# A change to a kernel

A Trainium2 kernel in raw Bass. Each change is traced through the code before it is run; then its result is given, and at the end why.

## The inputs

From the reference program:

~~~python
kernel_name = 'mk_hybrid_d1_jaxref_r4_7a97df'
~~~

The reference program's inputs, by name, type and shape:

~~~text
L0_attn_a_x: float32 [8, 512, 256]
L0_attn_a_c_attn_w: float32 [768, 256]
L0_attn_a_c_attn_b: float32 [768]
L0_attn_a_q2l_w: float32 [32, 16]
L0_attn_a_q2l_b: float32 [32]
L0_attn_a_kv2l_w: float32 [32, 16]
L0_attn_a_kv2l_b: float32 [32]
L0_attn_a_l2o_w: float32 [16, 32]
L0_attn_a_l2o_b: float32 [16]
L0_attn_a_wqk_w: float32 [32, 32]
L0_attn_a_wqk_b: float32 [32]
L0_attn_a_cproj_w: float32 [256, 256]
L0_attn_a_cproj_b: float32 [256]
L0_attn_b_gamma: float32 [256]
L0_attn_b_beta: float32 [256]
L0_attn_b_in_w: float32 [256, 1024]
L0_attn_b_conv_w: float32 [512, 4]
L0_attn_b_conv_b: float32 [512]
L0_attn_b_xproj_w: float32 [512, 96]
L0_attn_b_dt_w: float32 [64, 512]
L0_attn_b_dt_b: float32 [512]
L0_attn_b_A_log: float32 [512, 16]
L0_attn_b_D_skip: float32 [512]
L0_attn_b_conv_w_b: float32 [512, 4]
L0_attn_b_conv_b_b: float32 [512]
L0_attn_b_xproj_w_b: float32 [512, 96]
L0_attn_b_dt_w_b: float32 [64, 512]
L0_attn_b_dt_b_b: float32 [512]
L0_attn_b_A_log_b: float32 [512, 16]
L0_attn_b_D_skip_b: float32 [512]
L0_attn_b_merge_w: float32 [1024, 512]
L0_attn_b_out_w: float32 [512, 256]
L0_ffn_w_gate: float32 [704, 256]
L0_ffn_w_up: float32 [704, 256]
L0_ffn_w_down: float32 [256, 704]
~~~

## The kernel

This version passes the check below. Parts that the changes do not touch are left out, as marked.

~~~python
from contextlib import ExitStack
from itertools import chain
import numpy as np
import concourse.bass as bass
from concourse import mybir
from concourse.alu_op_type import AluOpType as ALU
ACT = mybir.ActivationFunctionType
AX = mybir.AxisListType
F32 = mybir.dt.float32
BF16 = mybir.dt.bfloat16
I32 = mybir.dt.int32
P = 128
B, T, C = 8, 512, 256
TT = T // P
CK = C // P
H, HD, L = 16, 16, 32
HPC = P // HD
HL = H * L
MT = HL // P
F = 704
FT = (F + P - 1) // P
FR = F - (FT - 1) * P
FH = F // 2
BLK = 16
# ... lines 25 to 31 stand in the diff
NU = NP * NQ
# ... lines 33 to 39 stand in the diff
NEG = -1e30
MAGIC = 1.5 * 2.0 ** 22
EXPONENT = 0x7F800000
LEAST, MOST = -1e-22, 1e25
TIE = 1.0 - 2.0 ** -22
EXP_SET = "natural_log_exp_and_others"
class Steps:
    def __init__(self, sem, known):
        self.sem, self.known = sem, known
        self.n = 0
        self.names = {}
    def mark(self, *name):
        self.n += 1
        if name:
            self.names[name] = self.n
        return 1
    def at(self, *name):
        return self.known.get(name, 1)
# ... lines 58 to 61 left out
    order, at, ready_t, ready_p = [], {}, {}, {}
# ... lines 63 to 87 left out
STEPS, HEAD_AT = attention_steps()
NS = len(STEPS)
LAST = [HEAD_AT[t, H - 1] for t in range(TT)]
RING = {i: n for n, i in enumerate(i for i in range(NS) if STEPS[i][0] == "S")}
# ... lines 92 to 96 left out
    return i
def earlier(i, n):
    return BY_RING.get(RING[i] - n, -1)
# ... lines 100 to 116 stand in the diff
    if b >= 1:
        stages += ["ffn2"]
    if b + 1 < B:
        stages += ["lat", "att", "ffn1", "early", "late"]
    out = [n for s in stages for n in VISITS[s]]
    assert len(out) <= 2 * NU, len(out)
    return out + [0] * (2 * NU - len(out))
# ... lines 124 to 129 left out
def hybrid_block(nc, known, d, out):
    with ExitStack() as ctx:
# ... lines 132 to 154 left out
        w_in = sb("w_in", [P, CK, 2 * DI])
        w_conv = sb("w_conv", [P, 2, DT, DC])
        b_conv = sb("b_conv", [P, 2, DT])
        w_x = sb("w_x", [P, 2, DT, XD])
        w_dt = sb("w_dt", [DR, 2, DI])
        b_dt = sb("b_dt", [P, 2, DT])
        neg_a = sb("neg_a", [P, 2, DT, DS])
        d_skip = sb("d_skip", [P, 2, DT])
        w_merge = sb("w_merge", [P, 2 * DT, DI])
# ... lines 164 to 180 left out
        def area(*shape, start=None, rows=P):
            if start is not None:
                place[0] = start
            n = int(np.prod(shape))
            a = place[0]
            place[0] += n
            assert place[0] <= ARENA, place[0]
            v = arena[0:rows, a:a + n]
            if len(shape) == 2:
                v = v.rearrange("p (a b) -> p a b", b=shape[1])
            if len(shape) == 3:
                v = v.rearrange("p (a b c) -> p a b c", b=shape[1], c=shape[2])
            return v
        ycat = area(2 * DT, T, start=0)
        soft = area(4, T)
        zt = soft[:, 3]
# ... lines 197 to 200 left out
        xT, xh, xq = area(CK, T), area(TT, C), area(TT, C)
        W = place[0]
        lat = [area(MT, T, start=W), area(MT, T)]
        val = area(TT * C + HD)
        at_cs = place[0]
        cs, sn = area(2, T), area(2, T)
        pr, prT = area(2, T, start=at_cs), area(3, T)
        yT, einv_wide = area(T, start=at_xT), area(T)
        qz = area(MT, 4, P)
        qnx = [area(2 * C, start=W), area(2 * C)]
        sg, hh, qn, qm = area(F), area(F), area(F), area(F)
# ... lines 212 to 222 stand in the diff
        rows_gu = area(2 * F * CK)
        rows_d = area(CK * F)
        qk17, bq17 = area(2, 2 * L, rows=17), area(3 * H, rows=17)
        kv2l_a, l2oT, mt17 = area(17, rows=L), area(HD, rows=L), area(HD, rows=17)
        lob = area(HD, rows=1)
        rep16, heads_of = area(P, rows=HD), area(HPC)
        bd, bdv = [area(HPC, 2 * L), area(HPC, 2 * L)], area(HPC, HD)
        a_log = area(2, DT * DS)
        psum = ctx.enter_context(nc.psum_tensor("banks", [P, 8, T], F32))
        rows_bc = scratch("rows_bc", (B, 2, 2 * DS, T))
        kept_x = scratch("kept_x", (B, P, TT, C))
        kept_zs = scratch("kept_zs", (B, P, DT, T))
        kept_xc = scratch("kept_xc", (B, 2, P, DT, T))
        kept_z = scratch("kept_z", (B, 2, P, DT, T))
        s_fold, s_mid, s_w = sem("fold_weights_loaded"), sem("front_weights_loaded"), sem("weights_loaded")
        s_xin, s_out = sem("x_loaded"), sem("out_stored")
        s_rows = [sem("b_c_rows_stored_0"), sem("b_c_rows_stored_1")]
        s_kept_x, s_kept_zs = sem("residual_stored"), sem("gate_stored")
        s_kept_xc = [sem("xc_stored_0"), sem("xc_stored_1")]
        s_kept_z = [sem("dt_input_stored_0"), sem("dt_input_stored_1")]
        s_x, s_yg = sem("residual_loaded"), sem("gate_loaded")
        s_zt = sem("dt_input_loaded")
# ... lines 245 to 247 left out
        V = Steps(sem("vector_steps"), known.get("V", {}))
        A = Steps(sem("scalar_steps"), known.get("A", {}))
        E = Steps(sem("tensor_steps"), known.get("E", {}))
        G = Steps(sem("gpsimd_steps"), known.get("G", {}))
# ... lines 252 to 306 left out
        def weight_rows(i):
            return rows_gu[:, i * F:i * F + F] if i < 2 * CK else rows_d[:, (i - 2 * CK) * F:(i - 2 * CK) * F + F]
# ... lines 309 to 313 left out
            return (3 + 4 * w + 2 * h + k) % 8
        def unit(K):
            b, k = divmod(K, NU)
# ... lines 317 to 325 stand in the diff
            return (SB[0], SB[1]) if j in (0, 2, 4, 5, 6) else (SB[2], SB[3])
        LAT_AT = (4, 6, 8, 10, 12, 15, 18, 20)
        def prep_bank(m):
            return SB[(2 + m) % 4]
        def dt_bank(m):
            return (SB[0], SB[1], SB[3], SB[2])[m]
# ... lines 332 to 336 left out
        def _(sp):
# ... lines 338 to 342 left out
                sp.dma_start(dst, src, allow_slow_non_contiguous=True).then_inc(s_mid, 16)
            for dst, src in loads:
                sp.dma_start(dst, src, allow_slow_non_contiguous=True).then_inc(s_w, 16)
            def merge(c, n):
                latest = min((c + 2 if n is None else n) - 1, B - 1)
                for v in range(MERGE_N):
                    if v == 0:
                        if c == B - 1:
                            store_out(c - 1)
                            sp.wait_ge(s_out, 16 * c)
                        if latest >= 0:
                            done = 16 * (latest + 1)
                            sp.wait_ge(s_kept_x, done)
                            sp.wait_ge(s_kept_zs, done)
                            for s in range(2):
                                sp.wait_ge(s_kept_xc[s], done)
                                sp.wait_ge(s_kept_z[s], done)
# ... lines 360 to 362 left out
                            sp.dma_start(xin[:, :, :], x_dram[n]).then_inc(s_xin, 16)
                        if c is not None:
                            sp.dma_start(yg, kept_zs[c]).then_inc(s_yg, 16)
                            sp.dma_start(x[:, :, :], kept_x[c]).then_inc(s_x, 16)
                    yield
            def store_out(c):
                sp.wait_ge(V.sem, V.at("ffn_out", c, 1, TT - 1))
                sp.dma_start(out_dram[c], x[:, :, :]).then_inc(s_out, 16)
            def latents(n):
                for v in range(LAT_N):
                    if v == 3 and n >= 2:
                        store_out(n - 2)
                    yield
            def prep(n):
                for v in range(PREP_N):
# ... lines 378 to 396 stand in the diff
                if c is not None:
                    yield from idle(FFN_N)
                if n is not None:
                    yield from latents(n)
                    yield from idle(ATT_N + FFN_N)
                    yield from prep(n)
            def load_z(g):
                b, p = divmod(g, NP)
                s, m = divmod(p, DT)
                if g >= 1:
                    sp.wait_ge(G.sem, G.at("soft_sum", g - 1))
                sp.wait_ge(s_kept_z[s], 16 * (b + 1))
                sp.dma_start(zt, kept_z[b, s, :, m]).then_inc(s_zt, 16)
            def load_xc(g):
                b, p = divmod(g, NP)
                s, m = divmod(p, DT)
                if g >= 2:
                    sp.wait_ge(V.sem, V.at("ycat", g - 2))
# ... lines 415 to 424 left out
            def spread_c(K):
# ... lines 426 to 431 left out
                elif K >= CS:
                    sp.wait_ge(V.sem, V.at("hc", K - CS, 1))
                rows = rows_bc[b, s, DS + 2 * q:DS + 2 * q + 2]
                sp.dma_start(rows_c[K % CS], rows.unsqueeze(0).to_broadcast([P, 2, T])).then_inc(s_c[K % CS], 16)
            drain(beside(None, 0))
            load_z(0)
            load_xc(0)
            for K in range(BS):
                spread_b(K)
            for K in range(CS):
                spread_c(K)
            for K in range(BS, BS + 2):
                spread_b(K)
            load_z(1)
            for b in range(B):
                visits = pace(b)
                side = beside(b - 1 if b >= 1 else None, b + 1 if b + 1 < B else None)
                for k in range(NU):
                    K = b * NU + k
                    g, q = divmod(K, NQ)
                    advance(side, visits[2 * k])
                    if K + BS + 2 < NK:
                        spread_b(K + BS + 2)
                    if K + CS < NK:
                        spread_c(K + CS)
                    if q == 0 and g + 1 < NG:
                        load_xc(g + 1)
                    if q == NQ - 2 and g + 2 < NG:
                        load_z(g + 2)
                    advance(side, visits[2 * k + 1])
            drain(beside(B - 1, None))
            store_out(B - 1)
            sp.wait_ge(s_out, 16 * B)
        @block.vector
        def _(v):
# ... lines 467 to 470 left out
            def scales(amax_, s):
                after(V.n)
                v.tensor_scalar(s, amax_, 1.0 / 6.0, 1e-12, ALU.mult, ALU.max).then_inc(V.sem, V.mark())
# ... lines 474 to 484 left out
            def magic(qm_):
                after(V.n)
                v.tensor_scalar(qm_, qm_, 1.0, MAGIC, ALU.max, ALU.mult).then_inc(V.sem, V.mark())
            def add_magic(qn_, qm_):
                after(V.n)
                v.tensor_tensor(qn_, qn_, qm_, ALU.add).then_inc(V.sem, V.mark())
# ... lines 491 to 495 left out
            def moments(w):
                after(V.n)
                v.tensor_tensor(moment[:, w, 0], stats[:, w, :, 1], stats[:, w, :, 4], ALU.add).then_inc(V.sem, V.mark())
                v.tensor_tensor(moment[:, w, 1], stats[:, w, :, 1], stats[:, w, :, 4], ALU.subtract
                                ).then_inc(V.sem, V.mark())
                v.tensor_tensor(moment[:, w, 2], stats[:, w, :, 2], stats[:, w, :, 5], ALU.add).then_inc(V.sem, V.mark())
                after(V.n)
                v.tensor_scalar(less_mean[:, w], moment[:, w, 0], -0.5, None, ALU.mult).then_inc(V.sem, V.mark())
                v.scalar_tensor_tensor(moment[:, w, 3], moment[:, w, 1], 0.25, moment[:, w, 1], ALU.mult, ALU.mult
                                       ).then_inc(V.sem, V.mark())
            def variance(w, *name):
# ... lines 507 to 510 left out
                v.tensor_scalar(ve[:, w], var[:, w], EPS, None, ALU.add).then_inc(V.sem, V.mark("var", *name))
            def merge(c, n):
                for i in range(MERGE_N):
# ... lines 514 to 523 left out
                    if c is not None:
                        if i in (3, 6, 8, 11):
                            j = (3, 6, 8, 11).index(i)
                            v.wait_ge(E.sem, E.at("merged", c, j))
                            if j == 0:
                                v.wait_ge(s_yg, 16 * (c + 1))
                            v.tensor_tensor(yg[:, j], yg[:, j], psum[:, SB[j]], ALU.mult
                                            ).then_inc(V.sem, V.mark("yg", c, j))
                        if 13 <= i < 13 + TT:
                            t = i - 13
                            v.wait_ge(E.sem, E.at("mamba", c, t))
                            if t == 0:
                                v.wait_ge(s_x, 16 * (c + 1))
# ... lines 537 to 542 left out
            def ffn(b, f):
                for i in range(FFN_N):
# ... lines 545 to 561 left out
                    for t in range(TT):
                        d = i - tile_at(t)
                        if d == 5:
                            v.wait_ge(E.sem, E.at("up", b, f, t))
                            v.wait_ge(A.sem, A.at("silu", b, f, t))
                            v.tensor_tensor(hh.rearrange("p (a b) -> p a b", b=FH),
                                            sg.rearrange("p (a b) -> p a b", b=FH),
                                            psum[:, SB[2]:SB[3] + 1, 0:FH], ALU.mult).then_inc(V.sem, V.mark("h", b, f, t))
# ... lines 570 to 585 left out
                        if d == 18:
                            v.wait_ge(E.sem, E.at("down", b, f, t))
                            v.tensor_tensor(x[:, t], x[:, t], psum[:, SB[4], 0:C], ALU.add
                                            ).then_inc(V.sem, V.mark("ffn_out", b, f, t))
                        if d == 19 and f == 0:
                            v.wait_ge(V.sem, V.at("ffn_out", b, f, t))
                            tile_stats(1, x[:, t], t)
                    yield
            def latents(n):
                for i in range(LAT_N):
                    for j, first in enumerate(LAT_AT):
                        w, m = divmod(j, MT)
                        for r, (to, table) in enumerate(((cs, cos), (sn, sin))):
                            if i == first + 1 + r:
                                v.wait_ge(E.sem, E.at("lat_ps", n, j, r))
                                if j >= 2:
                                    v.wait_ge(G.sem, G.at("lat", n, j - 2))
# ... lines 603 to 607 left out
            def attention(n):
                for i in range(ATT_N):
                    if 0 <= i - 1 < NS:
# ... lines 611 to 618 left out
                        if kind == "T":
                            v.wait_ge(E.sem, E.at("einvT", n, t))
                            v.wait_ge(A.sem, A.at("yT", n, t))
                            v.tensor_tensor(yT, yT, psum[:, bank], ALU.mult).then_inc(V.sem, V.mark("divided", n, t))
                        if kind == "P":
                            v.wait_ge(E.sem, E.at("proj", n, t))
                            if t == 0 and n >= 2:
                                v.wait_ge(s_out, 16 * (n - 1))
# ... lines 627 to 638 left out
            def prep(n):
                for i in range(PREP_N):
# ... lines 641 to 643 left out
                    if i == 2:
                        v.wait_ge(G.sem, G.at("rstd", n, "prep"))
                        v.tensor_tensor(ve3[:, :], rstd[:, 1], rstd[:, 1], ALU.mult).then_inc(V.sem, V.mark())
                        after(V.n)
# ... lines 648 to 668 stand in the diff
                if c is not None:
                    yield from ffn(c, 1)
                if n is not None:
# ... lines 672 to 675 left out
            def make_ycat(g):
# ... lines 677 to 679 left out
                if p == 0 and b >= 1:
                    v.wait_ge(E.sem, E.at("merged", b - 1, DT - 1))
                v.scalar_tensor_tensor(ycat[:, p], xcr[:, g % 2], d_skip[:, s, m:m + 1], psum[:, YB],
                                       ALU.mult, ALU.add).then_inc(V.sem, V.mark("ycat", g))
# ... lines 684 to 693 left out
            v.tensor_scalar(qk17[:, :, L:2 * L:2], qk17[:, :, 1:L:2], -1.0, None, ALU.mult).then_inc(V.sem, V.mark())
# ... lines 695 to 708 left out
            v.tensor_tensor(bdv, psum[:, 2, 0:HD].unsqueeze(1).to_broadcast([P, HPC, HD]),
                            heads_of.unsqueeze(2).to_broadcast([P, HPC, HD]), ALU.mult).then_inc(V.sem, V.mark("bdv"))
# ... lines 711 to 732 left out
            for b in range(B):
                visits = pace(b)
                side = beside(b - 1 if b >= 1 else None, b + 1 if b + 1 < B else None)
                for k in range(NU):
# ... lines 737 to 739 left out
                    for e in range(2):
# ... lines 741 to 746 left out
                        v.tensor_tensor_scan(products if e == 1 and shared(K) else factors, factors, products, 0.0,
                                             ALU.mult, ALU.add).then_inc(V.sem, V.mark("scan", K, e))
# ... lines 749 to 761 left out
        def _(g):
# ... lines 763 to 769 left out
            def merge(c, n):
# ... lines 771 to 800 left out
                                                    ).then_inc(G.sem, G.mark("lat", n, j))
# ... lines 802 to 833 left out
                                                ).then_inc(G.sem, G.mark("residual", n))
# ... lines 835 to 846 left out
                nc.gpsimd.tensor_tensor(soft[:, 1], soft[:, 1], soft[:, 3], ALU.add).then_inc(G.sem, G.mark("soft_sum", p))
# ... lines 848 to 915 left out
        def _(a):
            def copy(dst, src, *name):
                nc.scalar.activation(dst, src, ACT.Copy).then_inc(A.sem, A.mark(*name))
            def normalize(w, src, dst, t, *name):
                nc.scalar.activation(dst[:, t], src[:, t], ACT.Identity, bias=shift[:, w, t:t + 1],
                                     scale=rstd[:, w, t:t + 1]).then_inc(A.sem, A.mark(*name))
            def ffn(b, f):
                for i in range(FFN_N):
# ... lines 924 to 932 left out
                    for t in range(TT):
                        d = i - tile_at(t)
                        if d == 2:
                            a.wait_ge(E.sem, E.at("gate", b, f, t))
                            a.wait_ge(V.sem, V.at("h", b, f, t - 1) if t >= 1 else V.at("grid", b, f, "x", 1))
                            nc.scalar.activation(sg.rearrange("p (a b) -> p a b", b=FH), psum[:, SB[0]:SB[1] + 1, 0:FH],
                                                 ACT.Silu).then_inc(A.sem, A.mark("silu", b, f, t))
# ... lines 940 to 950 left out
            def latents(n):
                for i in range(LAT_N):
# ... lines 953 to 959 left out
                    for first, m in ((15, 0), (15, 1), (18, 2), (18, 3)):
                        if i == first:
                            a.wait_ge(E.sem, E.at("qf_ps", n, m))
                            nc.scalar.activation(lat[0][:, m], psum[:, SB[2 + m % 2]], ACT.Identity, bias=b_qk[:, 0:1],
                                                 scale=SCALE).then_inc(A.sem, A.mark("qf", n, m))
# ... lines 965 to 969 left out
            def attention(n):
                for i in range(ATT_N):
# ... lines 972 to 992 left out
                    for t in range(TT):
                        if i == LAST[t] + 5:
# ... lines 995 to 997 left out
                            copy(einv_wide.rearrange("p (h o) -> p h o", o=L),
                                 einv[:, t * H:t * H + H].unsqueeze(2).to_broadcast([P, H, L]), "einv_wide", n, t)
                        if i == LAST[t] + 6:
                            a.wait_ge(E.sem, E.at("mix", n, LAST[t]))
                            if t >= 1:
                                a.wait_ge(E.sem, E.at("proj", n, t - 1))
                            copy(yT, psum[:, SB[4]], "yT", n, t)
# ... lines 1005 to 1013 stand in the diff
                        for t in range(TT):
                            normalize(1, x, xh, t, "normed2", n, t)
                    if i == 4:
                        a.wait_ge(G.sem, G.at("rstd3", n))
                        a.wait_ge(A.sem, A.at("normed2", n, TT - 1))
                        for t in range(TT):
                            nc.scalar.activation(xq[:, t], xh[:, t], ACT.Copy, scale=rstd3[:, t:t + 1]
                                                 ).then_inc(A.sem, A.mark("normed3", n, t))
                    if i in (6, 7):
                        k = i - 6
                        a.wait_ge(E.sem, E.at("hT_ps", n, k))
                        nc.scalar.activation(xT[:, k], psum[:, SB[k]], ACT.Identity, bias=beta[:, k:k + 1],
                                             scale=gamma[:, k:k + 1]).then_inc(A.sem, A.mark("hT", n, k))
# ... lines 1027 to 1062 stand in the diff
                if c is not None:
                    yield from ffn(c, 1)
                if n is not None:
# ... lines 1066 to 1070 left out
            nc.scalar.activation(b_qk[:, :], b_qk[:, :], ACT.Copy, scale=SCALE).then_inc(A.sem, A.mark())
# ... lines 1072 to 1092 left out
            for k in range(CK):
                for c in range(3):
                    n = min(T, 2 * F - c * T)
                    a.wait_ge(E.sem, E.at("w_gu", k, c))
                    copy(w_gu[:, k, c * T:c * T + n], psum[:, c, 0:n], "w_gu", k, c)
            for c in range(FT):
                M = P if c < FT - 1 else FR
                a.wait_ge(E.sem, E.at("w_down", c // 2))
                copy(w_down[0:M, c], psum[0:M, c // 2, (c % 2) * C:(c % 2) * C + C], "set_up")
            drain(front)
            def soft_in(p):
                b, i = divmod(p, NP)
                s, m = divmod(i, DT)
                a.wait_ge(s_zt, 16 * (p + 1))
                if p >= 1:
                    a.wait_ge(G.sem, G.at("dt", p - 1))
                nc.scalar.activation(soft[:, 0], zt, ACT.Abs, bias=b_dt[:, s, m:m + 1]
                                     ).then_inc(A.sem, A.mark("soft_abs", p))
                nc.scalar.activation(soft[:, 1], zt, ACT.Relu, bias=b_dt[:, s, m:m + 1]
                                     ).then_inc(A.sem, A.mark("soft_relu", p))
            def soft_exp(p):
                a.wait_ge(A.sem, A.at("soft_abs", p))
                nc.scalar.activation(soft[:, 0], soft[:, 0], ACT.Exp, scale=-1.0).then_inc(A.sem, A.mark("soft_exp", p))
                a.wait_ge(A.sem, A.at("soft_exp", p))
                nc.scalar.activation(soft[:, 2], soft[:, 0], ACT.Identity, bias=1.0).then_inc(A.sem, A.mark("soft_one", p))
            def soft_ln(p):
                a.wait_ge(A.sem, A.at("soft_one", p))
                nc.scalar.activation(soft[:, 3], soft[:, 2], ACT.Ln).then_inc(A.sem, A.mark("soft_ln", p))
                a.wait_ge(A.sem, A.at("soft_ln", p))
                nc.scalar.activation(soft[:, 2], soft[:, 2], ACT.Identity, bias=minus_one[:, :]
                                     ).then_inc(A.sem, A.mark("soft_back", p))
            def factors(K, e):
# ... lines 1125 to 1131 left out
                nc.scalar.activation(psum[:, e], dt[:, (K // NQ) % 2], ACT.Exp,
                                     scale=neg_a[:, s, m, 2 * q + e:2 * q + e + 1]).then_inc(A.sem, A.mark("dA", K, e))
# ... lines 1134 to 1156 left out
            drain(beside(B - 1, None))
        @block.tensor
        def _(pe):
            def accumulate(dst, pairs, *name):
                for i, (lhs, rhs) in enumerate(pairs):
                    mm = pe.matmul(dst, lhs, rhs, start=(i == 0), stop=(i == len(pairs) - 1))
                if name:
                    mm.then_inc(E.sem, E.mark(*name))
            def turn(dst, src, *name):
                mm = pe.transpose(dst, src, ident[0:src.shape[0], 0:src.shape[0]])
                if name:
                    mm.then_inc(E.sem, E.mark(*name))
            summing = [False]
            def keep_busy():
                if summing[0]:
                    pe.matmul(psum[:, YB], zerob[:, :], identb[:, :].unsqueeze(1).to_broadcast([P, T // P, P]),
                              start=False, stop=False)
            def merge(c, n):
                for v in range(MERGE_N):
                    if c is not None:
                        for i in range(3 * v, min(3 * v + 3, 2 * DT * DT)):
                            j, k = divmod(i, 2 * DT)
                            if i == 0:
                                pe.wait_ge(V.sem, V.at("ycat", c * NP + NP - 2))
                                pe.wait_ge(A.sem, A.at("zraw", min(c + 1, B - 1), 1, DT - 1))
                                if c == B - 1:
                                    pe.wait_ge(V.sem, V.at("ffn_out", c - 1, 1, TT - 1))
                            if i == 2 * DT - 1:
                                pe.wait_ge(V.sem, V.at("ycat", c * NP + NP - 1))
                            mm = pe.matmul(psum[:, SB[j]], w_merge[:, k, j * P:j * P + P], ycat[:, k],
                                           start=(k == 0), stop=(k == 2 * DT - 1))
                            if k == 2 * DT - 1:
                                mm.then_inc(E.sem, E.mark("merged", c, j))
                        if 12 <= v < 12 + TT:
                            t = v - 12
                            if t == 0:
                                pe.wait_ge(V.sem, V.at("yg", c, DT - 1))
                            accumulate(psum[:, SB[t], 0:C],
                                       [(yg[:, k, t * P:t * P + P], w_out[:, k]) for k in range(DT)], "mamba", c, t)
                    yield
            def ffn(b, f):
                for i in range(FFN_N):
# ... lines 1199 to 1209 left out
                    for t in range(TT):
# ... lines 1211 to 1223 left out
                        if d in (12, 14):
                            half = (d - 12) // 2
                            if d == 12:
# ... lines 1227 to 1229 left out
                                else:
                                    pe.wait_ge(V.sem, V.at("ffn_out", b, f, t - 1))
# ... lines 1232 to 1243 left out
            def latents(n):
                for i in range(LAT_N):
# ... lines 1246 to 1251 left out
                    for j, first in enumerate(LAT_AT):
                        w, m = divmod(j, MT)
                        for r in range(2):
                            if i == first + r:
                                if j == 0 and r == 0:
                                    pe.wait_ge(A.sem, A.at("xT", n, CK - 1))
                                if j == 1 and r == 0 and n >= 2:
                                    pe.wait_ge(V.sem, V.at("ffn_out", n - 2, 1, TT - 1))
# ... lines 1260 to 1270 left out
                            pe.wait_ge(G.sem, G.at("lat", n, m))
# ... lines 1272 to 1285 left out
            def attention(n):
                for i in range(ATT_N):
# ... lines 1288 to 1297 left out
                    if 0 <= i - 5 < NS and STEPS[i - 5][0] == "S" and mixed_with(i - 5) == i - 5:
# ... lines 1299 to 1306 left out
                        for k in range(t + 1):
                            for head, slot, e in mine:
                                r, m = HEADS[head]
                                at, c = k * C + HD * (4 * m + r), e * (t + 1) + k
                                mm = pe.matmul(psum[L * r:L * r + L, SB[4], m * P:m * P + P], val[:, at:at + L],
                                               prT[:, slot, c * P:c * P + P], start=(k == 0), stop=(k == t))
                        mm.then_inc(E.sem, E.mark("mix", n, j))
                    if i < NS:
# ... lines 1315 to 1325 left out
                        if kind == "S":
                            kl = (t + 1) * P
                            if i == 0:
                                pe.wait_ge(G.sem, G.at("lat", n, 2 * MT - 1))
# ... lines 1330 to 1350 left out
            def prep(n):
                for i in range(PREP_N):
                    keep_busy()
                    if i in (5, 6):
                        k = i - 5
                        pe.wait_ge(A.sem, A.at("normed3", n, TT - 1))
# ... lines 1357 to 1381 stand in the diff
                if c is not None:
                    yield from ffn(c, 1)
# ... lines 1384 to 1388 left out
            def state_sum(K):
                g, q = divmod(K, NQ)
                if q == 0 and g >= 1:
                    pe.wait_ge(V.sem, V.at("ycat", g - 1))
# ... lines 1393 to 1395 left out
                for e in range(last + 1):
# ... lines 1397 to 1400 left out
                    mm = pe.matmul(psum[:, YB], ident[:, :], dBu[K % SLOTS][:, e],
                                   start=(q == 0 and e == 0), stop=(q == NQ - 1 and e == last))
                mm.then_inc(E.sem, E.mark("summed", K))
# ... lines 1404 to 1440 left out
            pe.wait_ge(G.sem, G.at("wq", 2 * CK - 1))
# ... lines 1442 to 1448 left out
            pe.wait_ge(G.sem, G.at("wq", 3 * CK - 1))
            for c in range(FT):
                M = P if c < FT - 1 else FR
                if c % 2 == 0:
                    pe.wait_ge(A.sem, A.at("w_gu", CK - 1, c // 2))
# ... lines 1454 to 1459 left out
            for b in range(B):
                visits = pace(b)
                side = beside(b - 1 if b >= 1 else None, b + 1 if b + 1 < B else None)
                for k in range(NU):
                    K = b * NU + k
                    if K >= 1:
                        state_sum(K - 1)
                    advance(side, visits[2 * k])
                    advance(side, visits[2 * k + 1])
            state_sum(NK - 1)
            drain(beside(B - 1, None))
        return {"V": V.table(), "A": A.table(), "E": E.table(), "G": G.table()}
def constants():
    bf16 = mybir.dt.np(BF16)
# ... lines 1474 to 1507 left out
~~~

## The check

Each version is built for the chip and then run in the instruction-level simulator with its race detector on. The run must end, and the outputs must be finite and agree with the reference within bounds. A version can fail by a data race, a semaphore race, a deadlock, NaN or inf, wrong values, a read of memory that it has not written, or a refusal by the build. The simulator fills memory that was never written with NaN and refuses most reads of bytes that still belong to an earlier tile.

## Change 1, to the kernel above

~~~diff
--- before.py
+++ after.py
@@ -25,7 +25,6 @@
 DI, DS, DC, DR = 512, 16, 4, 64
 DT = DI // P
 PAD = DC - 1
-TP = T + 2 * PAD
 XD = DR + 2 * DS
 EPS = 1e-5
 NP, NQ = 2 * DT, DS // 2
@@ -33,7 +32,7 @@
 NK = B * NU
 NG = B * NP
 SLOTS, BS, CS = 4, 2, 3
-ADDED, SHARED = range(21, 43), ()
+ADDED, SHARED = range(21, 43), tuple(range(15, NU, 2))
 YB = 2
 SB = (3, 4, 5, 6, 7)
 SCALE = float(L) ** -0.5
@@ -100,17 +99,17 @@
 def mixed_with(i):
     kind, t, o, n = STEPS[i]
     return i if n > 1 or o % 2 else i + 1
-MERGE_N, FFN_N, LAT_N, ATT_N, PREP_N = 18, 53, 26, NS + 3, 32
-PREP_EARLY = 25
+MERGE_N, FFN_N, LAT_N, ATT_N, PREP_N = 18, 53, 26, NS + 3, 27
+PREP_EARLY = 20
 VISITS = {
-    "merge": (1, 1, 0, 3, 2, 0, 2, 3, 3, 3),
-    "ffn2": (1, 1, 4, 6, 8, 6, 3, 0, 5, 4, 4, 3, 6, 2),
-    "lat": (4, 0, 0, 5, 0, 1, 1, 2, 1, 1, 5, 0, 2, 3, 0, 1),
-    "att": (0, 3, 2, 0, 2, 0, 2, 0, 4, 0, 3, 0, 2, 1, 0, 1, 2, 1, 1, 2, 2, 2,
-            0, 0, 5, 0, 4, 0, 3, 0, 1, 2, 1, 0, 4, 1, 2, 2, 0, 3, 4, 0, 0, 3),
-    "ffn1": (2, 10, 10, 1, 7, 8, 0, 7, 4, 2, 2),
-    "early": (4, 2, 0, 1, 0, 1, 3, 0, 5, 4, 0, 1, 3, 1),
-    "late": (0, 1, 0, 0, 0, 2, 0, 0, 1, 0, 2, 0, 0, 0, 0, 0, 0, 1, 0),
+    "merge": (1, 5, 4, 0, 1, 0, 1, 0, 1, 5),
+    "ffn2": (2, 4, 0, 6, 0, 11, 2, 6, 3, 4, 3, 4, 3, 5),
+    "lat": (1, 2, 2, 2, 1, 0, 3, 2, 4, 2, 0, 2, 0, 5, 0),
+    "att": (0, 2, 2, 1, 1, 1, 2, 1, 0, 3, 1, 0, 2, 1, 4, 4, 1, 0, 0, 2, 1, 1,
+            0, 3, 0, 2, 0, 4, 1, 1, 2, 1, 3, 1, 0, 4, 1, 2, 3, 0, 1, 3, 0, 0, 3),
+    "ffn1": (5, 2, 7, 9, 2, 5, 3, 4, 2, 6, 5, 3),
+    "early": (4, 2, 2, 1, 1, 1, 1, 1, 1, 1, 1, 1, 1, 1, 1),
+    "late": (1, 0, 1, 0, 1, 0, 1, 0, 1, 0, 1, 0, 1),
 }
 def pace(b):
     stages = ["merge"]
@@ -212,11 +211,11 @@
         qmx = sg[:, 0:2 * C]
         hq = area(2, F)
         hqT = area(2, FT, P)
-        xs = area(DT, TP, start=W)
+        zraw = [area(DT, T, start=W)]
         xc = [area(DT, T), arena[:, at_xT + CK * T:W].rearrange("p (a b) -> p a b", b=T)]
         xds = [area(T, rows=XD), area(T, rows=XD)]
         zs = area(DT, T)
-        zraw = zs
+        zraw += [zs]
         yg = arena[:, W:W + DT * T].rearrange("p (a b) -> p a b", b=T)
         qn_w, qm_w = [area(F, start=0), area(F)], [area(F), area(F)]
         wat = area(3 * CK, C)
@@ -317,9 +316,9 @@
             p, q = divmod(k, NQ)
             return b, p, q, p // DT, p % DT
         def added(K):
-            return K % NU in ADDED
+            return K < NK - NU and K % NU in ADDED
         def shared(K):
-            return K % NU in SHARED
+            return K >= NK - NU and K % NU in SHARED
         def tile_at(t):
             return 9 + 8 * t
         def lat_banks(j):
@@ -378,19 +377,19 @@
                     if v == 6:
                         sp.wait_ge(G.sem, G.at("residual", n))
                         sp.dma_start(kept_x[n], x[:, :, :]).then_inc(s_kept_x, 16)
-                    if v == 17:
+                    if v == 20:
                         sp.wait_ge(A.sem, A.at("z", n, DT - 1))
                         sp.dma_start(kept_zs[n], zs).then_inc(s_kept_zs, 16)
-                    for s, first in ((0, 19), (1, 25)):
-                        if v == first:
+                    for s, at_xc, at_rows, at_z in ((0, 16, 18, 23), (1, 20, 23, 26)):
+                        if v == at_xc:
                             sp.wait_ge(A.sem, A.at("xc", n, s, DT - 1))
                             sp.dma_start(kept_xc[n, s], xc[s]).then_inc(s_kept_xc[s], 16)
-                        if v == first + 2:
+                        if v == at_rows:
                             sp.wait_ge(A.sem, A.at("xds", n, s))
                             sp.dma_start(rows_bc[n, s], xds[s][DR:XD]).then_inc(s_rows[s], 16)
-                        if v == first + 5:
+                        if v == at_z:
                             sp.wait_ge(A.sem, A.at("zraw", n, s, DT - 1))
-                            sp.dma_start(kept_z[n, s], zraw).then_inc(s_kept_z[s], 16)
+                            sp.dma_start(kept_z[n, s], zraw[s]).then_inc(s_kept_z[s], 16)
                     yield
             def beside(c, n):
                 yield from merge(c, n)
@@ -648,21 +647,19 @@
                         v.tensor_tensor(ve3[:, :], ve3[:, :], var[:, 1], ALU.mult).then_inc(V.sem, V.mark())
                         after(V.n)
                         v.tensor_scalar(ve3[:, :], ve3[:, :], EPS, None, ALU.add).then_inc(V.sem, V.mark("var3", n))
-                    if i == 4:
-                        v.memset(xs[:, :, 0:PAD], 0.0).then_inc(V.sem, V.mark())
-                        v.memset(xs[:, :, PAD + T:TP], 0.0).then_inc(V.sem, V.mark("padded", n))
-                    for s, first in ((0, 11), (1, 17)):
-                        if first <= i < first + 6:
-                            half, k = divmod(i - first, DC - 1)
-                            k += 1
-                            o = k if s == 0 else 2 * PAD - k
-                            for m in (2 * half, 2 * half + 1):
-                                if k == 1:
+                    for s, first in ((0, 10), (1, 14)):
+                        if first <= i < first + DT:
+                            m = i - first
+                            for k in range(PAD):
+                                if k == 0:
                                     v.wait_ge(A.sem, A.at("tap", n, s, m))
                                 else:
                                     v.wait_ge(V.sem, V.at("conv", n, s, m, k - 1))
-                                v.scalar_tensor_tensor(xc[s][:, m], xs[:, m, o:o + T], w_conv[:, s, m, k:k + 1], xc[s][:, m],
-                                                       ALU.mult, ALU.add).then_inc(V.sem, V.mark("conv", n, s, m, k))
+                                late, early = slice(PAD - k, T), slice(0, T - PAD + k)
+                                to, at = (late, early) if s == 0 else (early, late)
+                                v.scalar_tensor_tensor(xc[s][:, m, to], psum[:, prep_bank(m), at], w_conv[:, s, m, k:k + 1],
+                                                       xc[s][:, m, to], ALU.mult, ALU.add
+                                                       ).then_inc(V.sem, V.mark("conv", n, s, m, k))
                     yield
             def beside(c, n):
                 yield from merge(c, n)
@@ -1005,9 +1002,12 @@
                     yield
             def prep(n):
                 def tap(s, m):
-                    o = 0 if s == 0 else 2 * PAD
-                    nc.scalar.activation(xc[s][:, m], xs[:, m, o:o + T], ACT.Identity, bias=b_conv[:, s, m:m + 1],
-                                         scale=w_conv[:, s, m, 0:1]).then_inc(A.sem, A.mark("tap", n, s, m))
+                    nc.scalar.activation(xc[s][:, m], psum[:, prep_bank(m)], ACT.Identity, bias=b_conv[:, s, m:m + 1],
+                                         scale=w_conv[:, s, m, PAD:DC]).then_inc(A.sem, A.mark("tap", n, s, m))
+                def activate(s):
+                    for m in range(DT):
+                        a.wait_ge(V.sem, V.at("conv", n, s, m, PAD - 1))
+                        nc.scalar.activation(xc[s][:, m], xc[s][:, m], ACT.Silu).then_inc(A.sem, A.mark("xc", n, s, m))
                 for i in range(PREP_N):
                     if i == 2:
                         a.wait_ge(G.sem, G.at("shift", n, "prep"))
@@ -1027,36 +1027,31 @@
                     if 9 <= i < 9 + DT:
                         m = i - 9
                         a.wait_ge(E.sem, E.at("xs_ps", n, m))
-                        copy(xs[:, m, PAD:PAD + T], psum[:, prep_bank(m)], "xs", n, m)
-                        a.wait_ge(V.sem, V.at("padded", n))
-                        a.wait_ge(A.sem, A.at("xs", n, m))
                         tap(0, m)
-                    if i == 16:
+                        if m == 0:
+                            a.wait_ge(G.sem, G.at("residual", n))
+                        tap(1, m)
+                    if i == 15:
+                        activate(0)
+                        nc.scalar.preload_act_table_set(EXP_SET)
+                    if i == 19:
                         for j in range(DT):
                             a.wait_ge(E.sem, E.at("z_ps", n, j))
                             nc.scalar.activation(zs[:, j], psum[:, prep_bank(j)], ACT.Silu).then_inc(A.sem, A.mark("z", n, j))
+                        activate(1)
                         nc.scalar.preload_act_table_set(EXP_SET)
-                    for s, first in ((0, 18), (1, 24)):
-                        if i == first:
-                            for m in range(DT):
-                                a.wait_ge(V.sem, V.at("conv", n, s, m, DC - 1))
-                                nc.scalar.activation(xc[s][:, m], xc[s][:, m], ACT.Silu).then_inc(A.sem, A.mark("xc", n, s, m))
-                            nc.scalar.preload_act_table_set(EXP_SET)
-                        if i == first + 2:
+                    for s, at_xd, first in ((0, 17, 21), (1, 22, 24)):
+                        if i in (first, first + 1):
+                            if s == 0 and i == first and n >= 1:
+                                a.wait_ge(s_kept_z[0], 16 * n)
+                            if s == 1 and i == first:
+                                a.wait_ge(s_kept_zs, 16 * (n + 1))
+                            for m in (2 * (i - first), 2 * (i - first) + 1):
+                                a.wait_ge(E.sem, E.at("dt_ps", n, s, m))
+                                copy(zraw[s][:, m], psum[:, dt_bank(m)], "zraw", n, s, m)
+                        if i == at_xd:
                             a.wait_ge(E.sem, E.at("xd_ps", n, s))
-                            copy(xds[s], psum[0:XD, SB[2]], "xds", n, s)
-                        if i in (first + 4, first + 5):
-                            if s == 0 and i == first + 4:
-                                a.wait_ge(s_kept_zs, 16 * (n + 1))
-                            if s == 1 and i == first + 4:
-                                a.wait_ge(s_kept_z[0], 16 * (n + 1))
-                            for m in (2 * (i - first - 4), 2 * (i - first - 4) + 1):
-                                a.wait_ge(E.sem, E.at("dt_ps", n, s, m))
-                                copy(zraw[:, m], psum[:, dt_bank(m)], "zraw", n, s, m)
-                    if 13 <= i < 13 + DT:
-                        if i == 13:
-                            a.wait_ge(G.sem, G.at("residual", n))
-                        tap(1, i - 13)
+                            copy(xds[s], psum[0:XD, SB[4]], "xds", n, s)
                     yield
             def beside(c, n):
                 yield from idle(MERGE_N)
@@ -1357,25 +1352,33 @@
                         for t in range(TT):
                             turn(psum[:, SB[k], t * P:t * P + P], xq[:, t, k * P:k * P + P],
                                  *(("hT_ps", n, k) if t == TT - 1 else ()))
-                    if 8 <= i < 8 + 2 * DT:
-                        m = (i - 8) % DT
-                        if i == 8:
+                    if 8 <= i < 8 + DT:
+                        m = i - 8
+                        if m == 0:
                             pe.wait_ge(A.sem, A.at("hT", n, CK - 1))
-                        if i >= 8 + DT:
-                            pe.wait_ge(A.sem, A.at("xs", n, m))
-                        at = (i - 8) * P
-                        accumulate(psum[:, prep_bank(m)], [(w_in[:, k, at:at + P], xT[:, k]) for k in range(CK)],
-                                   "xs_ps" if i < 8 + DT else "z_ps", n, m)
-                    for s, first in ((0, 19), (1, 25)):
-                        if i == first:
-                            pe.wait_ge(A.sem, A.at("xc", n, s, DT - 1))
-                            accumulate(psum[0:XD, SB[2]], [(w_x[:, s, k], xc[s][:, k]) for k in range(DT)], "xd_ps", n, s)
-                        if i in (first + 2, first + 3):
-                            if i == first + 2:
+                        accumulate(psum[:, prep_bank(m)],
+                                   [(w_in[:, k, m * P:m * P + P], xT[:, k]) for k in range(CK)], "xs_ps", n, m)
+                    if 15 <= i < 15 + DT:
+                        m = i - 15
+                        pe.wait_ge(V.sem, V.at("conv", n, 1, m, PAD - 1))
+                        accumulate(psum[:, prep_bank(m)],
+                                   [(w_in[:, k, DI + m * P:DI + m * P + P], xT[:, k]) for k in range(CK)], "z_ps", n, m)
+                    for s, at_xd, first in ((0, 16, 20), (1, 21, 23)):
+                        if i in (first, first + 1):
+                            if i == first:
                                 pe.wait_ge(A.sem, A.at("xds", n, s))
-                            for m in (2 * (i - first - 2), 2 * (i - first - 2) + 1):
+                            for m in (2 * (i - first), 2 * (i - first) + 1):
+                                if s == 0:
+                                    pe.wait_ge(A.sem, A.at("z", n, DT - 1))
+                                else:
+                                    pe.wait_ge(A.sem, A.at("zraw", n, 0, m))
                                 accumulate(psum[:, dt_bank(m)], [(w_dt[:, s, m * P:m * P + P], xds[s][0:DR])],
                                            "dt_ps", n, s, m)
+                        if i == at_xd:
+                            pe.wait_ge(A.sem, A.at("xc", n, s, DT - 1))
+                            if s == 1:
+                                pe.wait_ge(A.sem, A.at("xds", n, 0))
+                            accumulate(psum[0:XD, SB[4]], [(w_x[:, s, k], xc[s][:, k]) for k in range(DT)], "xd_ps", n, s)
                     yield
             def beside(c, n):
                 yield from merge(c, n)
~~~

### Trace

1. Hunks in diff order.
   - `TP` goes.
   - `SHARED` becomes the odd numbers 15..63.
   - `PREP_N` 32 to 27, `PREP_EARLY` 25 to 20, and new `VISITS`.
   - `xs` is replaced by `zraw[0]` at arena offset W; `zraw[1]` is `zs`.
   - `added` is limited to K < NK-NU, `shared` to K >= NK-NU.
   - SP: the stores of `zs`, `xc`, `xds` and `zraw[s]` move.
   - Vector: the padding memsets go, and the convolution reads `psum[:, prep_bank(m)]`.
   - Scalar: both taps read PSUM; silu, `xds` and `zraw` copies move.
   - Tensor: `z_ps` waits for the convolution; xd moves to SB[4]; new waits before `dt_ps`.

2. Counts. merge 1+5+4+0+1+0+1+0+1+5 = 18. ffn2 and ffn1 each sum to 53. lat sums to 26. att sums to 30+35 = 65, the same as the old tuple. early is 8+12 = 20 and late is 7, together 27. Entries are 10+14+15+45+12+15+13 = 124, and `len(out) <= 2 * NU` allows 128. Prep indices reach 26 (the SP `at_z` of s=1), inside `PREP_N` 27.

3. Arithmetic of the convolution. The old s=0 form adds w[k]·x[t+k-3], with k=0 in the tap. The new tap uses `w_conv[:, s, m, PAD:DC]`, one column, w[3] at shift 0. For k=0, `late` is 3..511 and `early` is 0..508, so out[t] += w[0]·x[t-3]. For k=2 the shift is 1. For s=1, `to` is early and `at` is late, giving x[t+3-k], which matches the old offset `2 * PAD - k`. The zero pad simply drops out. Each `scalar_tensor_tensor` has one PSUM tensor and one SBUF tensor, and 4-byte starts; that is legal by the PSUM rule of at most one PSUM tensor input. The last mark is k=2, and waits use `PAD - 1` = 2.

4. Arena. `zraw[0]` covers W..W+2048, `xc[0]` W+2048..4096, `xds` to W+5120, `zs` to W+7168; each later area starts 24 elements lower, so space shrinks. Does `zraw[0]` meet `yg` at W? SP in `merge` waits `s_kept_z[s]` for `done` before loading `yg` or `xin`. For merge(0, 2), latest is 1, so done is 32: both earlier stores have landed. Later writers at W (`lat`, `qnx`) work on data from `xin` or from the reloaded `x`, both loaded behind that wait. Scalar also waits `s_kept_z[0], 16 * n`. The areas `sg` and `hh` belong to `ffn(n, 0)`, which ends in `ffn_out` before prep's chain begins. No open pair remains.

5. `xc[1]` lies over `xh` and `xq`. `tap(1, 0)` has moved from i=13 to i=9. Readers of `xq` are the transposes of `hT_ps`; hT and `xs_ps` follow them. The residual path is covered by `a.wait_ge(G.sem, G.at("residual", n))` at m == 0. SP already waits for that mark at v == 6, so it is an early step; its own waits are left out.

6. `zs` as `zraw[1]`. z is written at i=19, stored at v=20, and overwritten at i=24 after `s_kept_zs, 16 * (n + 1)`. For n=0 that is 16. The next batch's z comes after merge's wait on `s_kept_z[1]`. Closed by those waits.

7. PSUM writes. `prep_bank` gives 5, 6, 3, 4. hT uses banks 3 and 4, and `xs_ps` waits for hT of CK-1. `z_ps` m waits conv(1, m, 2); that follows conv(0, m, 2) in Vector's count and, through its tap, Scalar's two reads. `dt_bank` gives 3, 4, 6, 5: s=0 waits z(3), s=1 waits zraw(0, m). Bank 7 holds xd: s=0 follows the finished ffn, s=1 waits xds 0. The next merge waits zraw(…, 1, 3), after every earlier Scalar read. No write meets an unordered access.

8. PSUM reads. At i=9 Scalar runs `tap(0, m)` then `tap(1, m)`, both from the same bank. Vector's first `conv(0, m, 0)` waits only for `tap(0, m)`, then reads that bank. For m=0 both may read bank 5 together; nothing orders the two reads. The Trainium skill's PSUM page counts ScalarE and VectorE reads of one bank and quadrant as a collision on the chip. Is it a fault of the check? The same words and bank are only read, so no value depends on order, and an ordinary race needs a write. Whether the simulator reports read against read is not shown. The question stays open, and it is the principal risk.

9. Deadlock. Each wait against its producer's index:
   - Vector 10 waits tap of Scalar 9; Vector 14 likewise.
   - Tensor 15 waits conv(1, 0) of Vector 14; Tensor 18 waits Vector 17.
   - Tensor 16 waits xc(0) of Scalar 15, which waits Vector 13.
   - Scalar 17 waits Tensor 16; Scalar 19 waits Tensor 18 and Vector 17.
   - Tensor 20 waits Scalar 17 and 19; Tensor 21 (xd of s=1) waits Scalar 19 and 17.
   - Scalar 21 waits Tensor 20; Scalar 22 waits Tensor 21 for both zraw and xds 1.
   - Tensor 23 waits Scalar 22 and 21; Scalar 24 waits Tensor 23 and SP 20.
   - SP at 16, 18, 20, 23, 26 waits Scalar 15, 17, 19, 22, 25.
   Every edge goes to a smaller index, and all engines share the same pacing, so there is no cycle in the prep stage.

10. The silu in place. `activate(s)` waits conv(s, m, 2) and rewrites `xc[s]`; `xd_ps` and the store wait for xc of DT-1. The `xds` rows are stored at v=18 and 23, after their copies. Removed marks "xs" and "padded" have no printed waiter left.

11. `shared`. It was never true with an empty `SHARED`. In the last batch, units 463, 465, …, 511 now use it. For e == 1 the scan writes `products` instead of `factors`; in-place forms are used either way. The GpSimd half, the `spread_c` branch before `elif K >= CS` and the counts in `state_sum` are left out. The visible `elif` shows a separate branch sits before the ordinary `hc` wait. No printed line contradicts it, but the path is newly exercised. `added` and `shared` are disjoint by K.

12. Weighing. Arithmetic, lifetimes, writes to PSUM and the wait graph all close. Two things stay open: the Scalar and Vector reads of one bank in step 8, which would come first in the opening prep, and the unseen half of step 11. The riskiest new write is Scalar's into `zraw[0]`, which the SP waits on `s_kept_z[s]` and Scalar's own wait close. The forecast is a pass, with a bank conflict between the two readers as the likeliest alternative.

Verdict before the run: it passes the check (chance of passing: 66 in 100).

### Result

The version failed with a data race.

~~~text
PsumBankConflict: PSUM bank conflict (core 0): DVE READ(banks) and the earlier Activation READ(banks) both use PSUM bank 5, partitions 0-31, and nothing orders them: the earlier instruction is Activation instruction #196 and engine DVE is only synchronized with Activation instructions through #195.
Prior Instruction I-16311 : ACT Activation wait:S[gpsimd_steps]>=37 out=[dt.float32@sb_arena_set+19456:[[29200, 128], [1, 512]]] in=[dt.float32@banks_set+2560:[[4096, 128], [1, 512]], dt.float32@sb_b_conv_set+4:[[8, 128], [1, 1]], dt.float32@sb_w_conv_set+19:[[32, 128], [1, 1]], 0] func=ActivationFunctionType.Identity  update:S[scalar_steps]++1
Current Instruction I-3304 : DVE TensorScalarPtr wait:S[scalar_steps]>=195 out=[dt.float32@sb_arena_set+23555:[[29200, 128], [1, 509]]] in=[dt.float32@banks_set+2560:[[4096, 128], [1, 509]], dt.float32@sb_w_conv_set:[[32, 128], [1, 1]], dt.float32@sb_arena_set+23555:[[29200, 128], [1, 509]]] op0=AluOpType.mult reverse0=False op1=AluOpType.add reverse1=False apply_transpose=False is_tensor_scalar_addr=False is_scalar_tensor_tensor=True is_tensor_tensor_scan=False negate_second_output=False  update:S[vector_steps]++1
~~~

## Trying a fix

Step 8 found this: Activation #196 is `tap(1, 0)` (`sb_w_conv_set+19`, bank 5), while DVE's `conv(0, 0, 0)` waits only for 195, `tap(0, 0)`. Every m shares the slip. Vector's first read must wait for `tap(1, m)`, the later of the two marks.

~~~diff
--- before.py
+++ after.py
@@ -653,5 +653,5 @@
                             for k in range(PAD):
                                 if k == 0:
-                                    v.wait_ge(A.sem, A.at("tap", n, s, m))
+                                    v.wait_ge(A.sem, A.at("tap", n, 1, m))
                                 else:
                                     v.wait_ge(V.sem, V.at("conv", n, s, m, k - 1))
~~~

Scalar marks `tap(1, m)` directly after `tap(0, m)`, so one wait covers both reads of the bank for every m, and s=1 keeps the wait it had. Vector index 10 still waits on Scalar index 9, and Scalar's `residual` wait likely completes early, so no cycle is expected. No count or space changes. The newly used `shared` path of the last batch, partly left out, could hold a fault that this one hid. Chance of passing: 85 in 100.

The patched version deadlocked.

~~~text
DeadlockException: Deadlock detected!
simulate(): machine quiescent with 7 timeline(s) still parked — deadlock:
  Core 0: SP waits for an instruction of its own.
  Core 0: SP is stuck at I-758 (DMACopy, kernel.py:408): dt_input_stored_0 (Sem111) is 32 and must be >= 48. SP I-785 (DMACopy, kernel.py:392) would add 16, but comes 14 instructions after this wait, on the same engine; 5 more instructions would add to it.
  Core 0: PL is stuck at I-13384 (EventSemaphore, just before kernel.py:866): b_spread_1 (Sem119) is 976 and must be >= 992. SP I-762 (DMACopy, kernel.py:423) would add 16, but comes 2 instructions after I-758, where SP is stuck; 194 more instructions would add to it.
[cut]
~~~

### A second try, on top of the first

The bank conflict is gone, and a deadlock that it hid now shows. SP is stuck in `load_z(16)`, which needs `16 * 3` = 48 on `s_kept_z[0]` and finds 32. SP itself issues that store at v == 23, later in its order. `load_z(16)` is issued at b=1, g=14, q=6, so k=54, just after `visits[108]`. With merge, ffn2, lat, att and ffn1, `early` starts at entry 10+14+15+45+12 = 96. The new `early` fills 96 to 110 and reaches only v=19; `late` reaches v=23 at entry 117. The old tuples reached their store, v=24, exactly at entry 108. Step 9 checked the prep stage alone. Moving `load_z` could leave Scalar's left-out call of `soft_in(16)` too early. The repair shortens both tuples, so that every engine visits v=23 by entry 108. The sums stay 20 and 7. The message is cut.

~~~diff
--- before.py
+++ after.py
@@ -109,6 +109,6 @@
             0, 3, 0, 2, 0, 4, 1, 1, 2, 1, 3, 1, 0, 4, 1, 2, 3, 0, 1, 3, 0, 0, 3),
     "ffn1": (5, 2, 7, 9, 2, 5, 3, 4, 2, 6, 5, 3),
-    "early": (4, 2, 2, 1, 1, 1, 1, 1, 1, 1, 1, 1, 1, 1, 1),
-    "late": (1, 0, 1, 0, 1, 0, 1, 0, 1, 0, 1, 0, 1),
+    "early": (4, 2, 2, 2, 2, 2, 2, 2, 2),
+    "late": (1, 1, 1, 1, 0, 1, 0, 1, 0, 1),
 }
 def pace(b):
~~~

`early` takes entries 96 to 104 and ends at v=19; the first four of `late` put v=20 to 23 at 105 to 108, before `load_z(g + 2)` at k=54. The b=0 pace is 14 entries earlier still. The total is 115 entries, within 128, and both sums match `PREP_EARLY` and `PREP_N`. Prep's printed waits need no later unit, so visiting earlier should add no cycle. The last batch's newly used `shared` path remains the main risk. Chance of passing: 80 in 100.

The patched version passed the check.

The run confirms both edits together; neither was tested alone to a pass, and nothing was run on a chip. The second try's words "every engine" rest partly on left-out lines: `advance` and the calls to it by Vector, Scalar and GpSimd are not printed, only those by the SP and Tensor. The patch cures both faults. It gives up the overlap of `conv(0, m, 0)` with `tap(1, m)` and part of the new, more even pacing of `early` and `late`. Another place to mend is the SP's `load_z(g + 2)` call, if issued later, but whether that suits Scalar's left-out `soft_in` call was a guess.

## Why change 1 failed

The deciding rule is on the Trainium skill's PSUM page, and the first run enforced it: two engines may not be on one bank and quadrant at once, reads against reads included. Before the change Scalar copied the bank into `xs`, and Vector's convolution read `xs` in SBUF, so these lines shared no bank.

The fault would matter on a chip: that page measured ScalarE-read with VectorE-read raising the collision error, with colliding reads mostly returning wrong data. This kernel on a chip: not run.

The second fault has its own rule. The SP takes its instructions in order, so a load that waits for a store which the same engine issues later can never start. `VISITS` and the place of `load_z(g + 2)` among the units are therefore one contract: the store of `zraw[0]` has to be visited before the next batch's first dt input is loaded. The old tuples kept that contract.

The trace in hindsight. Step 8 found the exact pair, bank 5 included, and then argued against it while leaving it open: "no value depends on order, and an ordinary race needs a write". That argument goes by values alone, and the first run reports a conflict of two reads. The step itself had cited the rule that reads collide. By that rule the missing order was a definite fault of the kernel; only whether the simulator reports it was left open. Step 12 then ranked it as an alternative to a pass. Step 7 asked only about writes, so it could not settle the question for the reads.

Step 12's claim that "the wait graph" closes went further than step 9 had shown. Step 9 compared prep indices with each other, and step 2 summed the entries of `VISITS`, but neither placed those entries on the units where the SP calls `load_z` for the next batch. The deadlock lay there, between prep and the main chain.

The sums in step 2, the offsets in step 4 and the indices in step 9 hold when recounted. Step 11's open point about `shared` did not fail: the patched version passed with it in place.

To carry over. When a change makes Scalar and Vector read the same PSUM bank and quadrant, check that waits order every pair of those reads, directly or through other instructions, because two unordered reads from different engines there are already a conflict. If one engine issues two readers, the other engine's wait has to cover the last of them, unless that last reader is itself ordered after the other engine's read. When a change moves work in a paced schedule, also check that each store is visited before the same queue issues a load that waits for it.
